# A change to a kernel

A Trainium2 kernel in raw Bass for eight cores. Each change is traced through the code before it is run; then its result is given, and at the end why.

## The inputs

From the reference program:

~~~python
kernel_name = 'mk_flamingo_gated_d1_seqx_r8_214b67'
~~~

The reference program's inputs, by name, type and shape, before any split over the cores:

~~~text
x: float32 [32, 64, 256]
ctx_2048: float32 [32, 64, 256]
g_xattn: float32 [1]
g_ffn: float32 [1]
L0_xattn_Wq: float32 [512, 64]
L0_xattn_Wkv: float32 [1024, 64]
L0_xattn_Wout: float32 [64, 512]
L0_xattn_bout: float32 [64]
L0_ffn_gate_w: float32 [8, 256]
L0_ffn_w1: float32 [8, 128, 256]
L0_ffn_w2: float32 [8, 256, 128]
L0_ffn_w3: float32 [8, 128, 256]
L0_ffn_ws1: float32 [128, 256]
L0_ffn_ws2: float32 [256, 128]
L0_ffn_ws3: float32 [128, 256]
~~~

## The kernel

This version passes the check below. Parts that the changes do not touch are left out, as marked.

~~~python
from contextlib import ExitStack
import numpy as np
import concourse.bass as bass
from concourse import mybir
F32 = mybir.dt.float32
F32R = mybir.dt.float32r
ALU = mybir.AluOpType
ACT = mybir.ActivationFunctionType
AX = mybir.AxisListType
CORES = 8
P = 128
B_ALL, C, N = 32, 64, 256
B = B_ALL // CORES
HEADS, DH = 8, 64
E_ROUTED, INTER = 8, 128
EXPERTS = E_ROUTED + 1
D = N
PAIRS = B // 2
TOK = B * C
JB = N // P
DB = D // P
EPS = 1e-5
LAG = 2
SECONDS_AFTER = {4: [0], 5: [1], 6: [2, 3], 7: [4], 8: [5, 6], 9: [7], 10: [8]}
SPLIT_AFTER = {4: [2], 5: [3, 4], 6: [5], 7: [6]}
ADDED_AFTER = {3: [0], 4: [1], 5: [2], 6: [3], 7: [4], 8: [5, 6]}
LATE = EXPERTS - 2
EARLY = 4
BUSY = {"start": 18, "products": 3, "keys": 2, "tokens": 1}
G_BUFS = LAG + 1
SPLIT_IN = {1: [0], 2: [1], 3: [2], 4: [3], 5: [4, 5], 6: [6], 7: []}
LOW_IN = {1: [], 2: [0, 1], 3: [], 4: [2, 3], 5: [4, 5], 6: [], 7: [6]}
AT_ONCE = 1
W_COLS = 2 * DB * INTER + D
UC = C + 1
K_ID, K_EARLIER = 0, P
K_GATE = K_EARLIER + E_ROUTED ** 2
K_BO = K_GATE + 2
K_ROUTE = K_BO + 1
K_COLS = K_ROUTE + DB * E_ROUTED
HALF = HEADS // 2
HALVES, DUOS = 2 * B, 4 * B
LAST = B - 1
TURNS = range(1, HALVES)
STEP = C // 2
MAX_ROWS = C + STEP + 1
COLS = 64
GROUPS = [(0, 1, 2), (3, 4, 5), (6, 7)]
LAST_GROUPS = [(0, 1), (2, 3), (4,), (5,), (6,), (7,)]
NG = len(GROUPS)
LAST_BANKS = NG * LAST + len(LAST_GROUPS) - 2
RING_PAIRS = 3
def uses_in(n):
    scores, maxima, keys = -n % RING_PAIRS, (1 - n) % RING_PAIRS, (2 - n) % RING_PAIRS
    other = [("Y", 0, keys)] if n == HALVES - 2 else []
    if n == 1:
        uses = [("S", 2 * n + 3, maxima), ("G", n + 2, keys), ("V", n - 1, keys), ("P", 2 * n + 1, scores), ("S", 2 * n + 4, maxima), ("M", n + 1, scores)]
    elif n == HALVES - 1:
        uses = [("P", 2 * n, scores), ("X", 0, maxima), ("P", 2 * n + 1, scores)]
    else:
        uses = [("P", 2 * n, scores), ("G", n + 2, keys), ("V", n - 1, keys), ("S", 2 * n + 3, maxima), ("M", n + 1, maxima if other else keys)]
        uses += [*other, ("S", 2 * n + 4, maxima), ("P", 2 * n + 1, scores)]
    many = {"P": DUOS, "S": 2 * HALVES, "G": HALVES, "V": 2 * LAST, "M": HALVES, "Y": 1, "X": 1}
    return [((use, i), pair) for use, i, pair in uses if i < many[use] and (use, i) not in HEAD]
HEAD = {("G", 0): 0, ("S", 0): 1, ("S", 1): 2, ("G", 1): 0, ("P", 0): 1, ("M", 0): 2, ("S", 2): 0, ("P", 1): 1, ("S", 3): 2,
        ("G", 2): 0, ("M", 1): 1, ("S", 4): 1, ("P", 2): 2}
PAIRS_USED = [*HEAD.items()] + [use for n in TURNS for use in uses_in(n)]
RING, PAIR_OF = [[used[k] for used in PAIRS_USED] for k in range(2)]
RING_AT = {use: n for n, use in enumerate(RING)}
EARLIER = [max((m for m in range(n) if PAIR_OF[m] == PAIR_OF[n]), default=None) for n in range(len(RING))]
def beside_keys(v):
    return ("G", v + 3) in RING_AT
def values_done(b, half):
    return 1 + (2 * (b - 1) + half + 1 if b > 0 else 0)
def groups_of(b):
    return GROUPS if b < LAST else LAST_GROUPS
def group_of(b, h):
    grp = [h in heads for heads in groups_of(b)].index(True)
    return groups_of(b)[grp], NG * b + grp
def normed(m):
    return m + 1 if m < NG * LAST else NG * LAST + LAST_GROUPS[m - NG * LAST][-1] + 1
def shape_constants():
    k = np.zeros((P, K_GATE), np.float32)
    k[:, K_ID:K_ID + P] = np.eye(P)
    k[:, K_EARLIER:K_GATE] = np.tri(E_ROUTED, k=-1).reshape(-1)
    return k
def need(eng, sem, value):
    if value > 0:
        eng.wait_ge(sem, value)
def build(nc, wqk, wvo, small, xc, xres, w_all, out):
    with ExitStack() as stack:
        def sb(name, shape, dt=F32):
            return stack.enter_context(nc.sbuf_tensor(name, shape, dt))
        def sem(name):
            return stack.enter_context(nc.semaphore(name))
        kst = sb("kst", [P, K_COLS])
        wqk_s = sb("wqk_s", [P, HEADS // 2, 2 * C])
        wvo_s = sb("wvo_s", [P, HEADS // 2, 2 * C])
        ident_r = sb("ident_r", [P, P], F32R)
        sel = sb("sel", [P, 2, P], F32R)
        mf = sb("mf", [P, HEADS // 2, C])
        mh = sb("mh", [P, HEADS // 2, C], F32R)
        ml = sb("ml", [P, HEADS // 2, C], F32R)
        nf = sb("nf", [P, HEADS, C])
        nh = sb("nh", [P, HEADS, C], F32R)
        nl = sb("nl", [P, HEADS, C], F32R)
        tg = sb("tg", [P, 2])
        tgb = sb("tgb", [P, 1])
        warm = sb("warm", [P, 1])
        euler = sb("euler", [P, PAIRS, E_ROUTED])
        minus_half = sb("minus_half", [P, B])
        eps = sb("eps", [P, B])
        w_raw = [sb(f"w_raw{e}", [P, W_COLS]) for e in range(EXPERTS)]
        w_hi = [sb(f"w_hi{e}", [P, W_COLS], F32R) for e in range(EXPERTS)]
        w_lo = [sb(f"w_lo{e}", [P, W_COLS], F32R) for e in range(EXPERTS)]
        xc_s = sb("xc_s", [P, B, 2, N])
        bn6 = sb("bn6", [P, B, 6])
        mv = sb("mv", [P, B, 2])
        ve = sb("ve", [P, B])
        rstd = sb("rstd", [P, B])
        xn = [sb(f"xn{b}", [P, N]) for b in range(B)]
        xh = [sb(f"xh{b}", [P, N], F32R) for b in range(B)]
        xl = [sb(f"xl{b}", [P, N], F32R) for b in range(B)]
        ch = [None] + [sb(f"ch{b}", [P, N], F32R) for b in range(1, B)]
        cl = [None] + [sb(f"cl{b}", [P, N], F32R) for b in range(1, B)]
        kh = [sb(f"kh{q}", [P, 2, N], F32R) for q in range(3)]
        kl = [sb(f"kl{q}", [P, 2, N], F32R) for q in range(3)]
        u = [sb(f"u{q}", [P, JB, HEADS, UC]) for q in range(2)]
        zeros = sb("zeros", [P, 1], F32R)
        nmax_first = sb("nmax_first", [P, JB, P], F32R)
        mx_first = sb("mx_first", [P, N], F32R)
        nmax = [sb(f"nmax{q}", [P, JB, P], F32R) for q in range(2)]
        mx = [sb(f"mx{q}", [P, N], F32R) for q in range(2)]
        ex = [sb(f"ex{q}", [P, 2, JB, N]) for q in range(4)]
        rz = sb("rz", [P, B, HEADS * JB])
        o = [sb(f"o{q}", [P, HEADS, JB, C]) for q in range(2)]
        acc = [sb(f"acc{t}", [P, JB, 2, C]) for t in range(PAIRS)]
        xr = sb("xr", [P, PAIRS, D])
        x1 = sb("x1", [P, PAIRS, D])
        bn6t = sb("bn6t", [P, PAIRS, 6])
        mvt = sb("mvt", [P, PAIRS, 2])
        vet = sb("vet", [P, PAIRS])
        rstdt = sb("rstdt", [P, PAIRS])
        tn = sb("tn", [P, PAIRS, D])
        xt = sb("xt", [P, DB, TOK])
        xth = sb("xth", [P, DB, TOK], F32R)
        xtl = sb("xtl", [P, DB, TOK], F32R)
        logit = sb("logit", [P, PAIRS, E_ROUTED])
        top = sb("top", [P, PAIRS])
        score = sb("score", [P, PAIRS, E_ROUTED])
        left = sb("left", [P, PAIRS, E_ROUTED])
        ties = sb("ties", [P, PAIRS, E_ROUTED, E_ROUTED])
        beats = sb("beats", [P, PAIRS, E_ROUTED, E_ROUTED])
        rank = sb("rank", [P, PAIRS, E_ROUTED])
        total = sb("total", [P, PAIRS])
        comb = sb("comb", [P, PAIRS, EXPERTS])
        hs = [sb(f"hs{q}", [P, TOK]) for q in range(2)]
        g = [sb(f"g{q}", [P, TOK]) for q in range(G_BUFS)]
        gh = [sb(f"gh{q}", [P, TOK], F32R) for q in range(G_BUFS)]
        gl = [sb(f"gl{q}", [P, TOK], F32R) for q in range(G_BUFS)]
        ys = [sb(f"ys{q}", [P, D]) for q in range(2)]
        ring_banks = stack.enter_context(nc.psum_tensor("ring_banks", [P, RING_PAIRS, 2, 512], F32))
        pa_banks = stack.enter_context(nc.psum_tensor("pa_banks", [P, 2, 512], F32))
        pa = [pa_banks[:, t, :] for t in range(2)]
        phu = [ring_banks[:, 2, 0, :], ring_banks[:, 2, 1, :], ring_banks[:, 0, 1, :], ring_banks[:, 1, 1, :]]
        def gate_of(e):
            return phu[e % len(phu)][:, 0:TOK]
        def up_of(e):
            return phu[(e + (e == EXPERTS - 1)) % len(phu)][:, TOK:2 * TOK]
        def hidden_of(e):
            return {LATE: phu[3][:, 0:TOK], EXPERTS - 1: phu[0][:, TOK:2 * TOK]}[e] if e >= LATE else g[e % G_BUFS][:, :]
        def by_tokens(e):
            return phu[e].rearrange("p (t m i) -> p t m i", t=PAIRS, i=INTER)
        def by_pairs(t):
            return t.rearrange("p (t i) -> p t i", t=PAIRS)
        def gate_and_up(e):
            return [by_tokens(e)[:, :, m, :] for m in range(2)] if e < EARLY else [by_pairs(gate_of(e)), by_pairs(up_of(e))]
        py = [pa, [ring_banks[:, q, 0, :] for q in range(2)]]
        def result_of(e, t):
            return (phu[2 + t] if e == LATE else py[t][min(e, LATE) % 2])[:, 0:D]
        mprod = ring_banks[:, 2, :, 0:HEADS // 4 * C].rearrange("p i (k c) -> p i k c", c=C)
        nprod = pa_banks[:, :, 0:HEADS // 2 * C].rearrange("p o (k c) -> p o k c", c=C)
# ... lines 183 to 255 left out
        ghi_done = sem("ghi_done")
        glo_done = sem("glo_done")
        glo_late = sem("glo_late")
        comb_done = sem("comb_done")
        y2_filled = [sem(f"y2_filled{t}") for t in range(PAIRS)]
        ys_done = sem("ys_done")
        y2_done = [sem(f"y2_done{t}") for t in range(PAIRS)]
        out_done = sem("out_done")
        def rows_of(g):
            return slice(C * g, C * g + C)
        def ring_of(use, i):
            return ring_banks[:, PAIR_OF[RING_AT[use, i]], :, :]
        def filled(eng, use, i):
            eng.wait_ge(ring_filled, RING_AT[use, i] + 1)
        def turned_rows(t):
            return ring_banks[:, 0, 1, 0:D].rearrange("p (d i) -> p d i", i=P) if t < PAIRS - 1 else pa_banks[:, 0:DB, 0:P]
        def by_duos(t):
            return t[:, :, :].rearrange("r (i p g) c -> r p i (g c)", p=2, g=2)
        def by_halves(t):
            return t.rearrange("r p (i g) c -> r p i (g c)", g=2)
        def w1_of(w, m, db):
            return w[:, (m * DB + db) * INTER:(m * DB + db + 1) * INTER]
        def w13_of(w, db):
            return w[:, 0:2 * DB * INTER].rearrange("p (m d i) -> p d m i", m=2, i=INTER)[:, db, :, :]
        def split_of(e):
            return (glo_early, e + 1) if e < EARLY else (glo_done, e - EARLY + 1) if e < LATE else (glo_late, e - LATE + 1)
        def w2_of(w):
            return w[:, 2 * DB * INTER:]
        def sums_bank(m):
            return ring_banks[:, m - LAST_BANKS, 0, :] if m >= LAST_BANKS else pa[m % 2]
        def group_units(t, heads):
            return t[:, 0:len(heads) * JB * UC].rearrange("p (k c) -> p k c", c=UC)
        def sums_of(t):
            return pa[1][:, N:2 * N] if t == PAIRS - 1 else ring_of("Y", t)[:, 0, 0:N]
        def logits_of(t):
            return ring_banks[:, 1, 0, E_ROUTED * t:E_ROUTED * (t + 1)]
        first_rows = ring_banks[0:MAX_ROWS, 0, :, N:N + JB * C]
        ZEROS = 3 + 2
        SEL = 1 + 4
# ... lines 295 to 317 left out
        def _(pe):
            def keep_busy(times, banks):
                for _ in range(times):
                    pe.matmul(banks[0:1, 0, 0:N], zeros[:, :], zeros[:, :].broadcast_to([P, N]), start=True, stop=True)
            def key_projections(i):
                pe.wait_ge(wqk_in[i], 16)
                for k in range(2 * i, 2 * i + 2):
                    for odd in range(2):
                        rows = rows_of(odd)
                        mm = pe.matmul(mprod[rows, i, k - 2 * i, :], wqk_s[rows, k, 0:C], wqk_s[rows, k, C:2 * C], start=True, stop=True)
                mm.then_inc(mprod_done, 1)
            def value_projections():
                pe.wait_ge(wvo_in, 16)
                for k in range(HEADS // 2):
                    for to in range(2):
                        for odd in range(2):
                            rows = rows_of(odd)
                            mm = pe.matmul(nprod[rows_of(to), odd, k, :], wvo_s[rows, k, 0:C], wvo_s[rows, k, C:2 * C], start=True, stop=True)
                mm.then_inc(nprod_done, 1)
# ... lines 337 to 385 left out
            def values_at_once():
                pe.wait_ge(nf_done, 1)
                for jb in range(JB):
                    rows = rows_of(jb)
                    mm = pe.matmul(pa[jb], xc_s[rows, 0, 1, P * jb:P * jb + P], nf[rows, :, :].rearrange("r h c -> r (h c)"), start=True, stop=True)
                mm.then_inc(first_values, 1)
# ... lines 392 to 406 left out
            def turned_maxima(out, of):
                for ib in range(JB):
                    for s in range(2):
                        rows = rows_of(s)
                        mm = pe.matmul(out[:, s, C * ib:C * ib + C], of[rows, ib, 0:MAX_ROWS], ident_r[rows, C * s:C * s + C], start=True, stop=True)
                return mm
            def max_rows(banks, m):
                pe.wait_ge(max_done, 2 * (m + 1))
                return turned_maxima(banks[0:MAX_ROWS, :, 0:JB * C], nmax[m % 2])
            def first_max_rows():
                pe.wait_ge(max_done, 1)
                pe.wait_ge(kh_done, 2)
                pe.wait_ge(consts_done, 1)
                pe.wait_ge(zero_done, ZEROS)
                turned_maxima(first_rows, nmax_first).then_inc(first_maxima, 1)
            def duo_products(banks, d):
                m, p = divmod(d, 2)
                b = m // 2
                pe.wait_ge(kl_done, m + 1)
                pe.wait_ge(xl_done, b + 1)
                for step, (w, moving) in enumerate(((kh, xh), (kl, xh), (kh, xl))):
                    for jb in range(JB):
                        for g in range(2):
                            rows = rows_of(g)
                            pe.matmul(banks[:, g, N * jb:N * jb + N], w[m % 3][rows, p, P * jb:P * jb + P], moving[b][rows, :],
                                      start=(step == 0 and jb == 0), stop=False)
            def duo_scores(banks, d):
# ... lines 434 to 436 left out
                if d == 0:
                    pe.wait_ge(sel_done, SEL)
                    pe.wait_ge(first_in, 1)
                else:
                    pe.wait_ge(mi_done, m + 1)
                rows_in = mx_first if d == 0 else mx[m % 2]
                for g in range(2):
                    rows = rows_of(g)
# ... lines 445 to 466 left out
            def turn_sums(banks, t):
                for p in range(2):
                    pe.wait_ge(acc_done[p], t + 1)
                for ib in range(JB):
                    mm = pe.transpose(sums_of(t)[:, P * ib:P * ib + P], acc[t][:, ib, :, :].rearrange("p b c -> p (b c)"), kst[:, K_ID:K_ID + P])
                return mm
            def residual_tokens(t):
                pe.wait_ge(xr_done, 1)
                pe.wait_ge(norm_done, normed(LAST_BANKS - 2))
                pe.matmul(sums_of(t), kst[:, K_ID:K_ID + P], xr[:, t, :], start=True, stop=False)
            def add_sums(t):
                pe.wait_ge(acc_done[0], t + 1)
                pe.wait_ge(norm_done, NG * LAST + HEADS)
                for ib in range(JB):
                    mm = pe.matmul(sums_of(t)[:, P * ib:P * ib + P], acc[t][:, ib, :, :].rearrange("p b c -> p (b c)"), kst[:, K_ID:K_ID + P],
                                   start=False, stop=(ib == JB - 1))
                return mm
            def turn_tokens(banks, t):
                for db in range(DB):
                    pe.wait_ge(tn_done, DB * t + db + 1)
                    mm = pe.transpose(turned_rows(t)[:, db, :], tn[:, t, P * db:P * db + P], kst[:, K_ID:K_ID + P])
                    if db < DB - 1:
                        mm.then_inc(turn_filled, 1)
                return mm
            def route(t):
                pe.wait_ge(xt_done, t + 1)
                for db in range(DB):
                    gate_t = kst[:, K_ROUTE + E_ROUTED * db:K_ROUTE + E_ROUTED * (db + 1)]
                    mm = pe.matmul(logits_of(t), xt[:, db, P * t:P * t + P], gate_t, start=(db == 0), stop=(db == DB - 1))
                return mm
# ... lines 497 to 500 left out
                    pe.wait_ge(xt_done, 1)
                for db in range(DB):
                    pe.wait_ge(xth_done, DB * t + db + 1)
                    pe.matmul(products, xth[:, db, cols], w13_of(w_hi[e], db), start=(db == 0), stop=False)
                    pe.matmul(products, xth[:, db, cols], w13_of(w_lo[e], db), start=False, stop=False)
                for db in range(DB):
                    pe.wait_ge(xtl_done, DB * t + db + 1)
                    mm = pe.matmul(products, xtl[:, db, cols], w13_of(w_hi[e], db), start=False, stop=(db == DB - 1))
                return mm
            def turn_hidden(e):
                pe.wait_ge(g_done, e + 1)
                for t in range(PAIRS):
                    mm = pe.transpose(phu[e][:, P * t:P * t + P], g[e % G_BUFS][:, P * t:P * t + P], kst[:, K_ID:K_ID + P])
                mm.then_inc(hidden_turned, 1)
            def first(e):
                pe.wait_ge(wl_done, e + 1)
                if e - len(phu) in range(EARLY):
                    pe.wait_ge(glo_early, e - len(phu) + 1)
                else:
                    need(pe, g_done, e - len(phu) + 1 + (e == EXPERTS - 1))
                for m, bank_ in enumerate((gate_of(e), up_of(e))):
                    for db in range(DB):
                        pe.matmul(bank_, w1_of(w_hi[e], m, db), xth[:, db, :], start=(db == 0), stop=False)
                        pe.matmul(bank_, w1_of(w_lo[e], m, db), xth[:, db, :], start=False, stop=False)
                    for db in range(DB):
                        mm = pe.matmul(bank_, w1_of(w_hi[e], m, db), xtl[:, db, :], start=False, stop=(db == DB - 1))
                    if e == EXPERTS - 1 and m == 0:
                        mm.then_inc(gate_filled, 1)
                mm.then_inc(hu_filled, 1)
            pe.wait_ge(nothing_done, 1)
            keep_busy(BUSY["start"], ring_of("G", 0))
            key_projections(0)
            ring("G", 0)
            key_projections(1)
            ring("S", 0)
            ring("S", 1)
            ring("G", 1)
            value_projections()
            first_max_rows()
            pe.wait_ge(max_done, 1)
            duo_products(ring_of("P", 0), 0)
            ring("P", 0)
            values_at_once()
            ring("M", 0)
            ring("S", 2)
            ring("P", 1)
            ring("S", 3)
            ring("G", 2)
            weighted(0)
            ring("M", 1)
            pe.wait_ge(max_done, 4)
            duo_products(ring_of("P", 2), 2)
            ring("S", 4)
            ring("P", 2)
            for n in TURNS:
                if n > 1:
                    ring("P", 2 * n)
                if n == 1:
                    ring("S", 2 * n + 3)
                    weighted(1)
                    ring("G", n + 2)
                    ring("V", n - 1)
                    ring("P", 2 * n + 1)
                    ring("S", 2 * n + 4)
                    weighted(2)
                    ring("M", n + 1)
                    continue
                ring("G", n + 2)
                ring("V", n - 1)
                ring("S", 2 * n + 3)
                weighted(2 * n - 1)
                if n < HALVES - 1:
                    weighted(2 * n)
                ring("M", n + 1)
                if n == HALVES - 2:
                    ring("Y", 0)
                if n == HALVES - 1:
                    ring("X", 0)
                ring("S", 2 * n + 4)
                ring("P", 2 * n + 1)
            weighted(DUOS - 2)
            weighted(DUOS - 1)
            residual_tokens(PAIRS - 1)
            hidden_by_tokens(0, 0)
            add_sums(PAIRS - 1).then_inc(ring_filled, 1)
            for e in range(1, EARLY - 1):
                hidden_by_tokens(e, 0)
            route(0)
            keep_busy(BUSY["tokens"], pa_banks)
            turn_tokens(None, PAIRS - 1).then_inc(ring_filled, 1)
            hidden_by_tokens(EARLY - 1, 0)
            def second(e):
                pe.wait_ge(*split_of(e))
                if e == 0:
                    pe.wait_ge(lg_done, 1)
                for t in range(PAIRS):
                    if e != LATE:
                        need(pe, (y2_done[0], ys_done)[t], min(e, LATE) - 1)
                    rows, y = slice(P * t, P * t + P), result_of(e, t)
                    pe.matmul(y, gh[e % G_BUFS][:, rows], w2_of(w_hi[e]), start=True, stop=False)
                    pe.matmul(y, gh[e % G_BUFS][:, rows], w2_of(w_lo[e]), start=False, stop=False)
                    mm = pe.matmul(y, gl[e % G_BUFS][:, rows], w2_of(w_hi[e]), start=False, stop=True)
                    mm.then_inc(y2_filled[t], 1)
            for e in range(EARLY):
                hidden_by_tokens(e, PAIRS - 1).then_inc(hu_filled, 1)
                if e == 0:
                    route(PAIRS - 1).then_inc(ring_filled, 1)
                if e >= LAG:
                    turn_hidden(e - LAG)
            for e in range(EARLY, EXPERTS + LAG):
                if e < EXPERTS:
                    first(e)
                for done in SECONDS_AFTER[e]:
                    second(done)
                if e - LAG < EARLY:
                    turn_hidden(e - LAG)
        @block.scalar
        def _(act):
            def context_high(b):
                act.wait_ge(*((xc1_in, 16) if b == 1 else (xc_in, 16)))
                act.activation(ch[b][:, :], xc_s[:, b, 1, :], ACT.Copy).then_inc(ch_done, 1)
            def key_weights(i):
                act.wait_ge(mprod_done, i + 1)
                act.activation(mf[:, 2 * i:2 * i + 2, :], mprod[:, i, :, :], ACT.Copy).then_inc(mf_done, 1)
            def value_weights():
                act.wait_ge(nprod_done, 1)
                act.activation(by_duos(nf), by_halves(nprod), ACT.Copy).then_inc(nf_done, 1)
            def keys_high(m):
                if not 0 <= m < HALVES:
                    return
                if m >= 3:
                    filled(act, "V", m - 3)
                else:
                    filled(act, "G", m)
                act.activation(kh[m % 3][:, :, :], ring_of("G", m)[:, :, 0:N], ACT.Copy).then_inc(kh_done, 1)
            def max_in(m):
                if not 0 <= m < HALVES:
                    return
                filled(act, "M", m)
                if m < 2:
                    act.wait_ge(mz_done, m + 2)
                act.activation(mx[m % 2][0:MAX_ROWS, :].rearrange("r (b s i) -> r b s i", s=2, i=C),
                               ring_of("M", m)[0:MAX_ROWS, :, 0:JB * C].rearrange("r s (b i) -> r b s i", i=C), ACT.Copy).then_inc(mi_done, 1)
            def first_max_in():
                act.wait_ge(first_maxima, 1)
                act.wait_ge(mz_done, 1)
                act.activation(mx_first[0:MAX_ROWS, :].rearrange("r (b s i) -> r b s i", s=2, i=C),
                               first_rows.rearrange("r s (b i) -> r b s i", i=C), ACT.Copy).then_inc(first_in, 1)
            def expo(d):
                if not 0 <= d < DUOS:
                    return
                filled(act, "P", d)
                need(act, av_filled, 2 * (d - 4) + 2)
                act.activation(ex[d % 4][:, :, :, :].rearrange("j g b i -> j g (b i)"), ring_of("P", d), ACT.Exp).then_inc(exp_done, 1)
            def first_values_out():
                act.wait_ge(first_values, 1)
                act.wait_ge(tanh_done, 1)
                act.activation(u[0][:, :, :, 0:C], pa_banks[:, :, :].rearrange("p b (h c) -> p b h c", c=C), ACT.Copy, scale=tg[:, 0:1]).then_inc(u_done, 1)
            def half_values_out(v):
                if v >= 2 * LAST:
                    return
                b, half = v // 2 + 1, v % 2
                filled(act, "V", v)
                need(act, av_filled, HEADS * (b - 1))
                act.activation(u[b % 2][:, :, HALF * half:HALF * (half + 1), 0:C],
                               ring_of("V", v)[:, :, N:2 * N].rearrange("p b (h c) -> p b h c", c=C), ACT.Copy, scale=tg[:, 0:1]).then_inc(u_done, 1)
            def weights_high(e):
                act.wait_ge(w_in[e], 16)
                act.activation(w_hi[e][:, :], w_raw[e][:, :], ACT.Copy).then_inc(wh_done, 1)
            def turned_high(t):
                if t < PAIRS - 1:
                    filled(act, "X", t)
                    act.activation(xth[:, :, P * t:P * t + P], turned_rows(t), ACT.Copy).then_inc(xth_done, DB)
                    return
                for db in range(DB):
                    act.wait_ge(*((turn_filled, (DB - 1) * t + db + 1) if db < DB - 1 else (ring_filled, len(RING) + 2)))
                    act.activation(xth[:, db, P * t:P * t + P], turned_rows(t)[:, db, :], ACT.Copy).then_inc(xth_done, 1)
            def turned(t):
                act.wait_ge(xtl_done, DB * (t + 1))
                act.activation(xt[:, :, P * t:P * t + P], turned_rows(t), ACT.Copy).then_inc(xt_done, 1)
            act.dma_start(xc_s[:, 0, 0, :], xc[:, 0, 0, :]).then_inc(x0_in, 16)
            act.dma_start(xc_s[:, 0, 1, :], xc[:, 0, 1, :]).then_inc(c0_in, 16)
            key_weights(0)
            keys_high(0)
            key_weights(1)
            act.wait_ge(mf_done, 2)
            act.activation(mh[:, :, :], mf[:, :, :], ACT.Copy).then_inc(mh_done, 1)
            keys_high(1)
            value_weights()
            first_max_in()
            act.wait_ge(small_in, 16)
            act.activation(tg[:, :], kst[:, K_GATE:K_GATE + 2], ACT.Tanh).then_inc(tanh_done, 1)
            expo(0)
            max_in(0)
            context_high(1)
            first_values_out()
            expo(1)
            keys_high(2)
            max_in(1)
            act.wait_ge(nf_done, 1)
            act.activation(nh[:, :, :], nf[:, :, :], ACT.Copy).then_inc(nh_done, 1)
            for n in TURNS:
                expo(2 * n)
                half_values_out(n - 1)
                keys_high(n + 2)
                if n % 2 and (n + 3) // 2 < B:
                    context_high((n + 3) // 2)
                if n == 1:
                    expo(2 * n + 1)
                    max_in(n + 1)
                    weights_high(0)
                    continue
                for e in SPLIT_IN[n]:
                    weights_high(e)
                max_in(n + 1)
                if n == HALVES - 1:
                    turned_high(0)
                expo(2 * n + 1)
            turned(0)
            for e in range(HALVES - 1, EXPERTS):
                weights_high(e)
            act.activation(warm[:, :], tg[:, 0:1], ACT.Silu).then_inc(table_done, 1)
            act.wait_ge(bnt_done, PAIRS)
            act.activation(x1[:, PAIRS - 1, :], sums_of(PAIRS - 1), ACT.Copy).then_inc(res_done, 1)
            turned_high(PAIRS - 1)
            turned(PAIRS - 1)
            def silu(e):
                act.wait_ge(*((hu_filled, e + 1) if e < EXPERTS - 1 else (gate_filled, 1)))
                need(act, g_done, e - 1)
                act.activation(by_pairs(hs[e % 2][:, :]), gate_and_up(e)[0], ACT.Silu).then_inc(silu_done, 1)
            def hidden_high(e):
                act.wait_ge(*((hidden_turned, e + 1) if e < EARLY else (g_done, e + 1)))
                need(act, y2_filled[1], e - G_BUFS + 1)
                act.activation(gh[e % G_BUFS][:, :], phu[e][:, 0:TOK] if e < EARLY else hidden_of(e), ACT.Copy).then_inc(ghi_done, 1)
            def result_out(e):
                act.wait_ge(y2_filled[1], e + 1)
                act.wait_ge(comb_done, 1)
                need(act, y2_done[1], e - 1)
                act.activation(ys[e % 2][:, :], result_of(e, 1), ACT.Copy, scale=comb[:, 1, e:e + 1]).then_inc(ys_done, 1)
            for e in range(EARLY):
                silu(e)
                if e == LAG:
                    hidden_high(0)
            hidden_high(1)
            for e in range(EARLY, EXPERTS - 1):
                silu(e)
                for done in SPLIT_AFTER[e]:
                    hidden_high(done)
                result_out(e - EARLY)
            result_out(EXPERTS - 1 - EARLY)
            hidden_high(EXPERTS - 2)
            silu(EXPERTS - 1)
            result_out(EXPERTS - LAG - 2)
            hidden_high(EXPERTS - 1)
            result_out(EXPERTS - LAG - 1)
        @block.vector
        def _(dve):
            for t in (nmax_first, *nmax):
                dve.memset(t[:, :, :].bitcast(F32), 0.0).then_inc(zero_done, 1)
            for q in range(2):
                dve.memset(u[q][:, :, :, C:UC], 1.0).then_inc(zero_done, 1)
            def stats(b):
                dve.wait_ge(*((x0_in, 16) if b == 0 else (xc1_in, 16) if b == 1 else (xc_in, 16)))
                dve.bn_stats(bn6[:, b, :], xc_s[:, b, 0, :]).then_inc(bn_done, 1)
            def aggregate(b):
                dve.wait_ge(bn_done, b + 1)
                dve.bn_aggr(mv[:, b, :], bn6[:, b, :]).then_inc(stats_done, 1)
            def norm_high(b):
                dve.wait_ge(rstd_done, min(b + 1, 3))
                dve.tensor_scalar(xh[b][:, :], xc_s[:, b, 0, :], mv[:, b, 0:1], rstd[:, b:b + 1], ALU.subtract, ALU.mult).then_inc(xh_done, 1)
            def norm_full(b):
                dve.tensor_scalar(xn[b][:, :], xc_s[:, b, 0, :], mv[:, b, 0:1], rstd[:, b:b + 1], ALU.subtract, ALU.mult).then_inc(xn_done, 1)
            def keys_low(m):
                if not 0 <= m < HALVES:
                    return
                if m == 1:
                    dve.wait_ge(first_in, 1)
                dve.wait_ge(kh_done, m + 1)
                dve.tensor_tensor(kl[m % 3][:, :, :], ring_of("G", m)[:, :, 0:N], kh[m % 3][:, :, :].bitcast(F32), ALU.subtract).then_inc(kl_done, 1)
            def maxima(s):
                if not 0 <= s < 2 * HALVES:
                    return
                m, p = divmod(s, 2)
                filled(dve, "S", s)
                to = nmax_first if s == 0 else nmax[m % 2]
                columns = to[:, :, :].rearrange("i b (g p c) -> i g b p c", p=2, c=STEP)[:, :, :, p, 0]
                dve.tensor_reduce(columns, ring_of("S", s).rearrange("i g (b j) -> i g b j", j=N), AX.X, ALU.max, negate=True).then_inc(max_done, 1)
            def denominators(b, grp):
                heads, m = groups_of(b)[grp], NG * b + grp
                dve.wait_ge(av_filled, HEADS * b + heads[-1] + 1)
                at = JB * heads[0]
                dve.reciprocal(rz[:, b, at:at + JB * len(heads)], group_units(sums_bank(m), heads)[:, :, C]).then_inc(rz_done, 1)
            def divide(b, grp):
                heads, m = GROUPS[grp], NG * b + grp
                dve.wait_ge(rz_done, m + 1)
                need(dve, acc_done[b % 2], b // 2)
                units, at = JB * len(heads), JB * heads[0]
                dve.tensor_tensor(o[b % 2].rearrange("p h b c -> p (h b) c")[:, at:at + units, :], group_units(sums_bank(m), heads)[:, :, 0:C],
                                  rz[:, b, at:at + units].unsqueeze(2).broadcast_to([P, units, C]), ALU.mult).then_inc(norm_done, 1)
            def divide_and_add(grp):
                heads, m = groups_of(LAST)[grp], NG * LAST + grp
                dve.wait_ge(rz_done, m + 1)
                for h in heads:
                    need(dve, norm_done, NG * LAST + h if h > 0 else 0)
                    for ib in range(JB):
                        unit, at = JB * heads.index(h) + ib, JB * h + ib
                        total, part, rest = acc[LAST // 2][:, ib, LAST % 2, :], group_units(sums_bank(m), heads)[:, unit, 0:C], rz[:, LAST, at:at + 1]
                        if h == 0:
                            ins = dve.tensor_scalar(total, part, rest, None, ALU.mult)
                        else:
                            ins = dve.scalar_tensor_tensor(out=total, in0=part, scalar=rest, in1=total, op0=ALU.mult, op1=ALU.add)
                    ins.then_inc(norm_done, 1)
            def normalized(d):
                if not 0 <= d < DUOS:
                    return
                b, k = divmod(d, 4)
                if b < LAST:
                    if k > 0:
                        denominators(b, k - 1)
                        divide(b, k - 1)
                else:
                    for grp, heads in enumerate(LAST_GROUPS):
                        if heads[-1] // 2 == k:
                            denominators(b, grp)
                            divide_and_add(grp)
            def residual(t):
                filled(dve, "Y", t)
                dve.wait_ge(xr_done, 1)
                dve.tensor_tensor(x1[:, t, :], sums_of(t), xr[:, t, :], ALU.add).then_inc(res_done, 1)
            def token_stats(t):
                if t < PAIRS - 1:
                    dve.wait_ge(res_done, t + 1)
                else:
                    dve.wait_ge(ring_filled, len(RING) + 1)
                dve.bn_stats(bn6t[:, t, :], x1[:, t, :] if t < PAIRS - 1 else sums_of(t)).then_inc(bnt_done, 1)
                dve.wait_ge(bnt_done, t + 1)
                dve.bn_aggr(mvt[:, t, :], bn6t[:, t, :]).then_inc(statt_done, 1)
            def token_norm(t):
                dve.wait_ge(res_done, t + 1)
                dve.wait_ge(rstdt_done, t + 1)
                for db in range(DB):
                    cols = slice(P * db, P * db + P)
                    dve.tensor_scalar(tn[:, t, cols], x1[:, t, cols], mvt[:, t, 0:1], rstdt[:, t:t + 1], ALU.subtract, ALU.mult).then_inc(tn_done, 1)
            def turned_low(t):
                cols = slice(P * t, P * t + P)
                if t < PAIRS - 1:
                    dve.wait_ge(xth_done, DB * (t + 1))
                    dve.tensor_tensor(xtl[:, :, cols], turned_rows(t), xth[:, :, cols].bitcast(F32), ALU.subtract).then_inc(xtl_done, DB)
                    return
                for db in range(DB):
                    dve.wait_ge(xth_done, DB * t + db + 1)
                    dve.tensor_tensor(xtl[:, db, cols], turned_rows(t)[:, db, :], xth[:, db, cols].bitcast(F32), ALU.subtract).then_inc(xtl_done, 1)
            def logits_out():
                dve.wait_ge(ring_filled, len(RING) + 3)
                dve.tensor_copy(logit[:, :, :].rearrange("p t e -> p (t e)"), ring_banks[:, 1, 0, 0:PAIRS * E_ROUTED]).then_inc(lg_done, 1)
# ... lines 856 to 908 left out
            def hidden_up(e):
                dve.wait_ge(silu_done, e + 1)
                if e == EXPERTS - 1:
                    dve.wait_ge(hu_filled, e + 1)
                if e >= G_BUFS:
                    dve.wait_ge(*split_of(e - G_BUFS))
                dve.tensor_tensor(by_pairs(hidden_of(e)), by_pairs(hs[e % 2][:, :]), gate_and_up(e)[1], ALU.mult).then_inc(g_done, 1)
            def hidden_low_early(e):
                dve.wait_ge(ghi_done, e + 1)
                dve.tensor_tensor(gl[e % G_BUFS][:, :], phu[e][:, 0:TOK], gh[e % G_BUFS][:, :].bitcast(F32), ALU.subtract).then_inc(glo_early, 1)
            def add_expert(e, t):
                dve.wait_ge(y2_filled[t], e + 1)
                need(dve, y2_done[t], e)
                dve.scalar_tensor_tensor(out=x1[:, t, :], in0=result_of(e, t), scalar=comb[:, t, e:e + 1], in1=x1[:, t, :],
                                         op0=ALU.mult, op1=ALU.add).then_inc(y2_done[t], 1)
            def over_experts(t):
                return t[:, :].unsqueeze(2).broadcast_to([P, PAIRS, E_ROUTED])
            def hidden_low_late(e):
                dve.wait_ge(ghi_done, e + 1)
                dve.tensor_tensor(gl[e % G_BUFS][:, :], hidden_of(e), gh[e % G_BUFS][:, :].bitcast(F32), ALU.subtract).then_inc(glo_late, 1)
            hidden_up(0)
            logits_out()
# ... lines 931 to 974 left out
            for e in range(LATE, EXPERTS):
                add_expert(e, 0)
            for e in range(LATE, EXPERTS):
                add_expert(e, 1)
        @block.gpsimd
        def _(pool):
            pool.memset(zeros[:, :].bitcast(F32), 0.0).then_inc(nothing_done, 1)
            pool.memset(minus_half[:, :], -0.5).then_inc(ve_done, 1)
            pool.memset(eps[:, :], EPS).then_inc(ve_done, 1)
            pool.memset(euler[:, :, :], float(np.e)).then_inc(euler_done, 1)
            for t in (mx_first, *mx):
                pool.memset(t[:, :].bitcast(F32), 0.0).then_inc(mz_done, 1)
            pool.memset(sel[:, :, :].bitcast(F32), 0.0).then_inc(sel_done, 1)
            pool.wait_ge(sel_done, 1)
            for r in range(4):
                pool.memset(sel[STEP * r:STEP * r + 1, r % 2, :].bitcast(F32), 1.0).then_inc(sel_done, 1)
            pool.wait_ge(sel_done, SEL)
            pool.wait_ge(ve_done, 2)
            def rstd_of(bs, at):
                pool.wait_ge(stats_done, bs.stop)
                pool.tensor_tensor(ve[:, bs], mv[:, bs, 1], eps[:, bs], ALU.add).then_inc(ve_done, 1)
                pool.wait_ge(ve_done, at + 2)
                pool.tensor_tensor(rstd[:, bs], ve[:, bs], minus_half[:, bs], ALU.pow).then_inc(rstd_done, 1)
            def context_low(b):
                pool.wait_ge(ch_done, b)
                pool.tensor_tensor(cl[b][:, :], xc_s[:, b, 1, :], ch[b][:, :].bitcast(F32), ALU.subtract).then_inc(cl_done, 1)
            def x_low(b):
                pool.wait_ge(xn_done, b + 1)
                pool.wait_ge(xh_done, b + 1)
                pool.tensor_tensor(xl[b][:, :], xn[b][:, :], xh[b][:, :].bitcast(F32), ALU.subtract).then_inc(xl_done, 1)
            def weights_low(e):
                pool.wait_ge(wh_done, e + 1)
                pool.tensor_tensor(w_lo[e][:, :], w_raw[e][:, :], w_hi[e][:, :].bitcast(F32), ALU.subtract).then_inc(wl_done, 1)
            def add_first_heads(b):
                pool.wait_ge(norm_done, NG * b + 2)
                s = o[b % 2].rearrange("p h b c -> p h (b c)")
                pool.tensor_tensor(s[:, 0:3, :], s[:, 0:3, :], s[:, 3:6, :], ALU.add).then_inc(add_done, 1)
                pool.wait_ge(add_done, 2 * b + 1)
                pool.tensor_tensor(s[:, 0, :], s[:, 0, :], s[:, 2, :], ALU.add).then_inc(add_done, 1)
            def add_last_heads(b):
                pool.wait_ge(norm_done, NG * (b + 1))
                pool.wait_ge(add_done, 2 * (b + 1))
                pool.tensor_tensor(o[b % 2][:, 0:2, :, :], o[b % 2][:, 0:2, :, :], o[b % 2][:, HEADS - 2:HEADS, :, :], ALU.add).then_inc(two_done, 1)
                pool.wait_ge(two_done, b + 1)
                pool.tensor_tensor(acc[b // 2][:, :, b % 2, :], o[b % 2][:, 0, :, :], o[b % 2][:, 1, :, :], ALU.add).then_inc(acc_done[b % 2], 1)
            def residual_x():
                pool.wait_ge(xr_in, 16)
                pool.wait_ge(tg_done, 1)
                pool.tensor_tensor(xr[:, :, :].rearrange("p t d -> p (t d)"), xr[:, :, :].rearrange("p t d -> p (t d)"),
                                   tgb[:, :].broadcast_to([P, PAIRS * D]), ALU.add).then_inc(xr_done, 1)
            def token_rstd(t):
                pool.wait_ge(statt_done, t + 1)
                pool.tensor_tensor(vet[:, t:t + 1], mvt[:, t, 1:2], eps[:, 0:1], ALU.add).then_inc(vet_done, 1)
                pool.wait_ge(vet_done, t + 1)
                pool.tensor_tensor(rstdt[:, t:t + 1], vet[:, t:t + 1], minus_half[:, 0:1], ALU.pow).then_inc(rstdt_done, 1)
            rstd_of(slice(0, 1), 1)
            x_low(0)
            pool.wait_ge(small_in, 16)
            pool.tensor_scalar(ident_r[:, :], kst[:, K_ID:K_ID + P], 1.0, None, ALU.mult).then_inc(consts_done, 1)
            pool.wait_ge(mh_done, 1)
            pool.tensor_tensor(ml[:, :, :], mf[:, :, :], mh[:, :, :].bitcast(F32), ALU.subtract).then_inc(ml_done, 1)
            context_low(1)
            rstd_of(slice(1, 2), 2)
            pool.wait_ge(rstd_done, 2)
            pool.tensor_scalar(xn[1][:, :], xc_s[:, 1, 0, :], mv[:, 1, 0:1], rstd[:, 1:2], ALU.subtract, ALU.mult).then_inc(xn_done, 1)
            x_low(1)
            pool.wait_ge(nh_done, 1)
            pool.tensor_tensor(nl[:, :, :], nf[:, :, :], nh[:, :, :].bitcast(F32), ALU.subtract).then_inc(nl_done, 1)
            for n in TURNS:
                if n == 5:
                    residual_x()
                if n % 2 and (n + 3) // 2 < B:
                    context_low((n + 3) // 2)
                if n % 2 == 0 and n // 2 + 1 < B:
                    x_low(n // 2 + 1)
                if n == 1:
                    rstd_of(slice(2, B), 3)
                if n == HALVES - 1:
                    pool.wait_ge(tn_done, DB)
                for e in LOW_IN[n][:1]:
                    weights_low(e)
                if n % 2 and n < HALVES - 1:
                    add_first_heads(n // 2)
                if n % 2 == 0:
                    add_last_heads(n // 2 - 1)
                if n == HALVES - 2:
                    token_rstd(0)
                for e in LOW_IN[n][1:]:
                    weights_low(e)
            weights_low(LATE)
            token_rstd(PAIRS - 1)
            pool.wait_ge(tn_done, DB * PAIRS)
            weights_low(EXPERTS - 1)
            def hidden_low(e):
                pool.wait_ge(ghi_done, e + 1)
                need(pool, y2_filled[1], e - G_BUFS + 1)
                pool.tensor_tensor(gl[e % G_BUFS][:, :], g[e % G_BUFS][:, :], gh[e % G_BUFS][:, :].bitcast(F32), ALU.subtract).then_inc(glo_done, 1)
            def add_result(e):
                pool.wait_ge(ys_done, e + 1)
                need(pool, y2_done[1], e)
                pool.tensor_tensor(x1[:, 1, :], x1[:, 1, :], ys[e % 2][:, :], ALU.add).then_inc(y2_done[1], 1)
            pool.wait_ge(left_done, 1)
            pool.wait_ge(euler_done, 1)
            pool.tensor_tensor(score[:, :, :], euler[:, :, :], left[:, :, :], ALU.pow).then_inc(rexp_done, 1)
            for e in range(EARLY, EXPERTS - 1):
                add_result(e - EARLY)
                if e < LATE:
                    hidden_low(e)
            for e in range(EXPERTS - 1 - EARLY, LATE):
                add_result(e)
def kernel(**inputs):
    from concourse import bacc
    from concourse.bass_utils import run_bass_kernel_spmd
    def get(name):
        return np.ascontiguousarray(inputs[name])
    def by_pairs(w):
        return w.reshape(HEADS // 2, P, C).transpose(1, 0, 2)
    wq, wkv, wo = get("L0_xattn_Wq"), get("L0_xattn_Wkv"), get("L0_xattn_Wout")
    wk, wv, wo_t = by_pairs(wkv[:HEADS * DH]), by_pairs(wkv[HEADS * DH:]), by_pairs(wo.T)
    w1 = np.concatenate([get("L0_ffn_ws1")[None], get("L0_ffn_w1")])
    w3 = np.concatenate([get("L0_ffn_ws3")[None], get("L0_ffn_w3")])
    w2 = np.concatenate([get("L0_ffn_ws2")[None], get("L0_ffn_w2")])
    w13_t = np.stack([w1, w3], axis=1).reshape(EXPERTS, 2, INTER, DB, P).transpose(0, 4, 1, 3, 2).reshape(EXPERTS, P, -1)
    gates = np.concatenate([get("g_xattn"), get("g_ffn")])
    bout = get("L0_xattn_bout")
    gate_t = get("L0_ffn_gate_w").T.reshape(DB, P, E_ROUTED).transpose(1, 0, 2).reshape(P, -1)
    shared = {
        "wqk": np.concatenate([wk, by_pairs(wq)], axis=2), "wvo": np.concatenate([wv, wo_t], axis=2),
        "small": np.concatenate([shape_constants(), np.tile(gates, (P, 1)), np.concatenate([bout, bout])[:, None], gate_t], axis=1),
        "w_all": np.concatenate([w13_t, w2.transpose(0, 2, 1)], axis=2),
    }
    x, ctx = get("x"), get("ctx_2048")
    def of_core(core):
        xs, cs = (t[B * core:B * core + B].transpose(1, 0, 2) for t in (x, ctx))
        rows = np.stack([xs, cs], axis=2)
        tokens = x[B * core:B * core + B].reshape(PAIRS, P, N).transpose(1, 0, 2)
        own = {"xc": np.concatenate([rows, rows]), "xres": tokens}
        return {f"in_{k}": np.ascontiguousarray(a) for k, a in (shared | own).items()}
    arrays = [of_core(core) for core in range(CORES)]
    nc = bacc.Bacc("TRN2", target_bir_lowering=False, num_devices=CORES)
    names = ("wqk", "wvo", "small", "xc", "xres", "w_all")
    args = [nc.dram_tensor(f"in_{k}", arrays[0][f"in_{k}"].shape, F32, kind="ExternalInput").ap() for k in names]
    out = nc.dram_tensor("out", (P, PAIRS, N), F32, kind="ExternalOutput").ap()
    build(nc, *args, out)
    r = run_bass_kernel_spmd(nc, arrays, core_ids=list(range(CORES)))
    return np.concatenate([r.results[c]["out"].transpose(1, 0, 2).reshape(B, C, N) for c in range(CORES)])
~~~

## The check

Each version is built for the chip and then run in the instruction-level simulator with its race detector on. The run must end, and the outputs must be finite and agree with the reference within bounds. A version can fail by a data race, a semaphore race, a deadlock, NaN or inf, wrong values, a read of memory that it has not written, or a refusal by the build. The simulator fills memory that was never written with NaN and refuses most reads of bytes that still belong to an earlier tile.

## Change 1, to the kernel above

~~~diff
--- before.py
+++ after.py
@@ -25,6 +25,7 @@
 SPLIT_AFTER = {4: [2], 5: [3, 4], 6: [5], 7: [6]}
 ADDED_AFTER = {3: [0], 4: [1], 5: [2], 6: [3], 7: [4], 8: [5, 6]}
 LATE = EXPERTS - 2
+SECOND_HALF_FIRST = (4, 5, 6)
 EARLY = 4
 BUSY = {"start": 18, "products": 3, "keys": 2, "tokens": 1}
 G_BUFS = LAG + 1
@@ -593,7 +594,7 @@
                 pe.wait_ge(*split_of(e))
                 if e == 0:
                     pe.wait_ge(lg_done, 1)
-                for t in range(PAIRS):
+                for t in (reversed(range(PAIRS)) if e in SECOND_HALF_FIRST else range(PAIRS)):
                     if e != LATE:
                         need(pe, (y2_done[0], ys_done)[t], min(e, LATE) - 1)
                     rows, y = slice(P * t, P * t + P), result_of(e, t)
~~~

### Trace

1. The diff has two hunks.
   - Hunk 1 adds the tuple `SECOND_HALF_FIRST = (4, 5, 6)`.
   - Hunk 2 reverses the `t` loop of `second(e)` for those experts. It touches reads of `gh`/`gl[e % G_BUFS]`, the banks `result_of(e, t)`, the waits on `y2_done[0]` and `ys_done`, and the increments of `y2_filled[t]`.

2. Operands. G_BUFS = 3, PAIRS = 2, EXPERTS = 9, LATE = 7, EARLY = 4. `rows`, `y` and `need(...)` are all indexed by `t`, so each half keeps its own bank and wait. Expert 4 now writes t=1 into ring_banks pair 0 half 0, then t=0 into pa[0]. Shapes, flags and counts are the same, so nothing becomes illegal for the engine.

3. Does the new order deadlock? PE runs first(7), then second(4), first(8), second(5), second(6).
   - second(4) t=1 needs ys_done >= 3, which result_out(2) gives; ACT issues it in its e=6 trip.
   - second(5) t=1 needs ys_done >= 4, from result_out(3) in the e=7 trip.
   - second(6) t=1 needs ys_done >= 5, from result_out(4), which waits y2_filled[1] >= 5, given by second(4) t=1.
   - The t=0 waits are y2_done[0] >= 3, 4 and 5, fed by adds of earlier experts.
   
   No printed wait points forward, so no cycle appears.

4. Do the result readers still see their own half? `result_out(e)` waits y2_filled[1] >= e + 1 and reads `result_of(e, 1)`. `add_expert(e, t)` waits y2_filled[t] >= e + 1. Each semaphore still counts one increment per expert in order, so these hold.

5. Who takes y2_filled[1] to mean that both halves are finished? `hidden_high(e)` has `need(act, y2_filled[1], e - G_BUFS + 1)` and then writes all of `gh[e % G_BUFS][:, :]`, both 128-column halves. `hidden_low(e)` does the same on `gl`. Under the old order t=1 came last, and the Trainium skill (TensorE) states that matmuls complete in program order, so the t=1 increment covered the t=0 reads.

6. Trips for `hidden_low`: e = 4, 5, 6 wait for 2, 3, 4, meaning second(1), second(2), second(3). None is reversed, so these close. `hidden_high` for e = 3..6 waits for 1..4, second(0)..second(3), also unreversed.

7. `hidden_high(7)` waits y2_filled[1] >= 5, which now comes from second(4) t=1. After it PE still has three matmuls for t=0. They read `gh[4 % 3]` = gh[1] columns 0:128 and gl[1] in the same columns. `hidden_high(7)` writes gh[7 % 3] = gh[1], columns 0:256. Does another wait order them?
   - Its other wait is g_done >= 8, from hidden_up(7). That needs silu_done 8 and split_of(4) = (glo_done, 1). silu(7) needs hu_filled 8 from first(7), which PE issues before second(4).
   - ACT precedes it with result_out(4), which also waits only y2_filled[1] >= 5, comb_done and y2_done[1] >= 3.
   - y2_filled[0] >= 5, the increment that follows the t=0 reads, is waited on by add_expert(4, 0) on DVE. The DVE loop is partly left out. `ADDED_AFTER` has 7: [4], whose name places that add after expert 7, hence behind the hidden_up(7) that feeds g_done 8.
   
   No printed line closes it.

8. Expert 8 repeats it. `hidden_high(8)` waits y2_filled[1] >= 6 (second(5) t=1) and g_done >= 9, while second(5) t=0 reads gh[2] = gh[8 % 3]. hidden_up(8) needs first(8), which PE issues before second(5), and `ADDED_AFTER` has 8: [5, 6]. silu(8) and result_out(5) on ACT add no wait on y2_filled[0]. The same gap stands. Second(6) used gh[0], which no later expert rewrites, so its reversal is harmless there.

9. gl for 7 and 8 is written by `hidden_low_late`, which waits only ghi_done. gl[1] has the same exposure unless the unseen DVE order puts add_expert(4, 0) first.

10. Weighing: deadlock, operand legality and the result banks close. The fault met first is the ACT write of gh[1] in hidden_high(7) against the PE reads of second(4) t=0, ordered by nothing printed; gh[2] follows. In time the ACT copy of result_out(4) may well let PE finish first, so values could come out right, but a detector of ordering should report it. The remaining doubt is the hidden DVE order. The forecast is a data race on SBUF.

Verdict before the run: it fails with a data race (chance of passing: 6 in 100).

### Result

The version failed with a data race.

~~~text
RaceCondition: Single-core race (core 0)
WRITE(gh1) without proper synchronization with prior op READ(gh1) which is PE instruction #852, but this WRITE is only synchronized with PE instructions through #850.
Prior Instruction I-1243 :  PE Matmult out=[dt.float32@pa_banks_set:[[1024, 128], [1, 256]]] in=[dt.float32r@w_lo4_set+512:[[768, 128], [1, 256]], dt.float32r@gh1_set:[[256, 128], [1, 128]]] start_tensor_calc=False stop_tensor_calc=False tile_size=(128, 128) tile_position=(0, 0) 
Current Instruction I-1506 : ACT Activation wait:S[y2_filled1]>=5 out=[dt.float32r@gh1_set:[[256, 128], [1, 256]]] in=[dt.float32@ring_banks_set+1536:[[3072, 128], [1, 256]], 0, 1, 0] func=ActivationFunctionType.Copy  update:S[ghi_done]++1
~~~

## Trying a fix

Step 7 found it. PE #852 is the `w_lo4` matmul of `second(4)` t=0, reading `gh1` into `pa_banks`; ACT I-1506 is `hidden_high(7)`, whose `y2_filled1` >= 5 covers PE only through #850. Step 8's gap on gh[2] needs the same `y2_filled[0]` wait.

~~~diff
--- before.py
+++ after.py
@@ -732,4 +732,5 @@
             def hidden_high(e):
                 act.wait_ge(*((hidden_turned, e + 1) if e < EARLY else (g_done, e + 1)))
+                need(act, y2_filled[0], e - G_BUFS + 1)
                 need(act, y2_filled[1], e - G_BUFS + 1)
                 act.activation(gh[e % G_BUFS][:, :], phu[e][:, 0:TOK] if e < EARLY else hidden_of(e), ACT.Copy).then_inc(ghi_done, 1)
~~~

Waiting on both halves puts the gh[1] and gh[2] writes after all reads by `second(4)` and `second(5)`. `hidden_low_late` follows through `ghi_done`, so gl is covered. The awaited t=0 halves need only y2_done[0] >= 3 and 4, from earlier adds, so no cycle is expected. Later increments of `y2_filled[0]` follow the counted ones on PE, so no semaphore race should arise. The unseen DVE order leaves a small risk. Chance of passing: 92 in 100.

The patched version passed the check.

The run confirms that waiting on both halves orders the `gh` writes in the simulator; it was not run on a chip. The patch cures the fault. For each expert one of the two waits implies the other, so order is added only for experts 7 and 8, whose copies give up their overlap with the t=0 matmuls. `hidden_low_late` is covered through `ghi_done`; `hidden_low` waits on experts 1 to 3, whose halves were not reversed. The forecast's "need only y2_done[0]" is false: `second(e)` first runs `pe.wait_ge(*split_of(e))` and its t=1 half. Its "from earlier adds" leans on left-out DVE lines.

## Why change 1 failed

A buffer may be rewritten only after every earlier read of it, and a wait on one half's count proves, of PE's own work, only what PE finished up to that increment. The rule comes from the message and the code. Before the change t=1 ran last, and the Trainium skill's TensorE page says matmuls complete in program order, so its count also covered t=0.

On a chip nothing printed holds ACT back, so it can overwrite gh1 before or during those reads and spoil expert 4's result for t=0. How often is not run.

The trace in hindsight. Step 7 decided it, and its buffer index 7 % 3 = 4 % 3 = 1 and count 7 - 3 + 1 = 5 recount correctly.

Steps 7, 8 and 9 leaned on the left-out DVE order, steps 7 and 8 by a guess from the name and entries of `ADDED_AFTER`. The message settles that doubt for gh1: no other route orders ACT past #850.

Step 8's second gap was not reported by a run of its own. The patched version closes it, since `hidden_high(8)` waits for `y2_filled[0]` >= 6. Step 9's exposure of gl is closed there through `ghi_done`. Step 10's remark that PE may finish first in time is not run.

To carry over. When a change reorders the halves of a PE loop that signal separate semaphores, find every wait that used the formerly last half's count as proof that the whole shared buffer had been read, and check the reuse distance (here 3 experts) for each reordered index.
